# A change to a kernel

A Trainium2 kernel in raw Bass. Each change is traced through the code before it is run; then its result is given, and at the end why.

## The inputs

From the reference program:

~~~python
kernel_name = 'mk_seq_postln_d1_jaxref_r4_55e439'
~~~

The reference program's inputs, by name, type and shape:

~~~text
L0_attn_x: float32 [2, 2048, 256]
L0_attn_Wq: float32 [1024, 256]
L0_attn_Wk: float32 [1024, 256]
L0_attn_Wv: float32 [256, 256]
L0_attn_Wdl: float32 [192, 256]
L0_attn_Wdt: float32 [16, 256]
L0_attn_Wout: float32 [256, 256]
L0_attn_A_log: float32 [16]
L0_attn_dt_bias: float32 [16]
L0_attn_Lp: float32 [16, 12]
L0_attn_ln_g: float32 [256]
L0_attn_ln_b: float32 [256]
L0_ffn_wf: float32 [256, 256]
L0_ffn_uf: float32 [256, 256]
L0_ffn_bf: float32 [256]
L0_ffn_wi: float32 [256, 256]
L0_ffn_ui: float32 [256, 256]
L0_ffn_bi: float32 [256]
L0_ffn_wc: float32 [256, 256]
L0_ffn_uc: float32 [256, 256]
L0_ffn_bc: float32 [256]
L0_ffn_wo: float32 [256, 256]
L0_ffn_uo: float32 [256, 256]
L0_ffn_bo: float32 [256]
L0_ffn_in_c: float32 [256]
~~~

## The kernel

This version passes the check below. Parts that the changes do not touch are left out, as marked.

~~~python
import numpy as np
import concourse.bass as bass
from concourse import mybir
from contextlib import ExitStack
P = 128
F32 = mybir.dt.float32
F32R = mybir.dt.float32r
ALU = mybir.AluOpType
ACT = mybir.ActivationFunctionType
AX = mybir.AxisListType
H = 16
LV = 12
NL = LV + 1
NT = 4096
NC = NT // P
CB = 16
NSG = NC // 2
NG = 4 * NC
NEG = -1.0e30
LN2_64 = 64.0 * float(np.log(2.0))
# ... lines 21 to 39 stand in the diff
        n = s + 13 - d
# ... lines 41 to 49 left out
    sg, j = (s + 9) // 8, (s + 9) % 8
    return [(sg, j)] if 1 <= sg < NSG else []
def chunk_at(s, d):
    return (s - d) // 4 if s >= d and (s - d) % 4 == 0 and (s - d) // 4 < NC else None
# ... lines 54 to 58 left out
        ci, cc = s // 4, (s // 4) % CB
# ... lines 60 to 65 left out
    for sg, j in token_jobs(s):
        if j == 3:
            out += [("cgt", sg, 0)]
    for sg, j in token_jobs(s):
# ... lines 70 to 72 left out
MISC = {}
for _s in STEPS:
    for _job in misc_jobs(_s):
        MISC[_job] = (len(MISC) % 2, len(MISC) // 2)
INTER = {ci: n for n, ci in enumerate([c for c in range(NC) if c % CB])}
STATE = {ci: n for n, ci in enumerate([c for c in range(NC) if c % CB < CB - 1])}
# ... lines 79 to 93 left out
YUSE = {u: n for n, u in enumerate([u for u in UNITS if u[0] == "t" or (u[0] == "o" and u[1] < 16)])}
# ... lines 95 to 101 left out
def program(nc, x, xT, wqk, wtok, wout, wffn, cst, bcv, fv, out):
    ctx = ExitStack()
    with ctx:
        def sb(name, shape, dt=F32):
            return ctx.enter_context(nc.sbuf_tensor(name, shape, dt))
# ... lines 107 to 124 stand in the diff
        lr1 = sb("lr1", [P, 1])
        rs1 = sb("rs1", [P, 1])
# ... lines 127 to 136 left out
        def sb1(name, shape, dt=F32):
            return first.enter_context(nc.sbuf_tensor(name, shape, dt))
        xH, xL = [[sb1(f"{n}{i}", [P, 2, 256], F32R) for i in range(2)] for n in ("xH", "xL")]
# ... lines 140 to 165 stand in the diff
        zr = [sb1(f"zr{i}", [P, 256]) for i in range(2)]
# ... lines 167 to 169 left out
        c1 = [sb(f"c1{i}", [P, 2, 512]) for i in range(2)]
# ... lines 171 to 174 left out
        ident = cs[:, C_ID:C_ID + 128]
# ... lines 176 to 178 left out
        w0 = [t[:, :, :].rearrange("p m t -> p (m t)") for t in (QT[1], KT[1])]
        def kt(ap):
# ... lines 181 to 192 stand in the diff
        a_wh, a_xh, a_ea, a_qk = sem("a_wh"), sem("a_xh"), sem("a_ea"), sem("a_qk")
        a_u, a_l1, a_lw, a_ln = sem("a_u"), sem("a_l1"), sem("a_lw"), sem("a_ln")
        a_dv, a_dec, a_coef = sem("a_dv"), sem("a_dec"), sem("a_coef")
        a_e, a_sd, a_yt = sem("a_e"), sem("a_sd"), sem("a_yt")
# ... lines 197 to 208 stand in the diff
        def wcol(n, mt=None):
            return slice(256 * n + 128 * mt, 256 * n + 128 * mt + 128) if mt is not None else slice(256 * n, 256 * n + 256)
        block = ctx.enter_context(nc.Block())
        @block.sync
        def _(e):
            def load_xt(sg):
# ... lines 215 to 222 stand in the diff
                    e.dma_start(w0[k][:, c], kt(wqk)[:, k, c]).then_inc(l_wq[i], 16)
            load_xt(1)
            for sg in range(NSG):
                e.dma_start(xs[:, 2 * sg:2 * sg + 2, :], xv[:, 2 * sg:2 * sg + 2, :]).then_inc(l_x[sg], 16)
# ... lines 227 to 247 left out
        def _(e):
            def mm(o, a, b, start=True, stop=True):
                return e.matmul(o, a, b, start=start, stop=stop)
            def tr(o, i):
                return e.transpose(o, i, ident)
            def mm3(o, aH, aL, bH, bL, start, stop):
# ... lines 254 to 305 stand in the diff
                        e.wait_ge(m_free[m], u)
                    for q in range(4):
                        t = tr(MB[m][:, 128 * q:128 * q + 128], KT[b][:, 4 * n + q, 128 * c:128 * c + 128])
                    t.then_inc(p_kt, 1)
            def inter(ci):
                cc, c, b = ci % CB, ci % 2, (ci // 2) % 2
                nb = cc.bit_length()
                e.wait_ge(a_sd, 2 * (STATE[ci - 1] + 1))
                for e2 in range(2):
                    m, u = MISC["inter", ci, e2]
                    e.wait_ge(m_free[m], u)
                    for p in range(4):
                        t = mm(MB[m][:, 128 * p:128 * p + 32 * nb], QT[b][:, 4 * e2 + p, 128 * c:128 * c + 128],
                               Sd[:, 4 * e2 + p, :, 0:16 * nb])
                    t.then_inc(p_in, 1)
            def state(ci):
                sg, c, b = ci // 2, ci % 2, (ci // 2) % 2
                m, u = MISC["state", ci, 0]
                e.wait_ge(m_free[m], u)
                km, ku = MISC["keys", ci, 0]
                e.wait_ge(m_free[km], ku + 1)
                km, ku = MISC["keys", ci, 1]
                e.wait_ge(m_free[km], ku + 1)
                e.wait_ge(d_vw, sg + 1)
                for p in range(8):
                    t = mm(MB[m][:, 32 * p:32 * p + 32], Kt[:, 128 * p:128 * p + 128], Vw[b][:, c, 32 * p:32 * p + 32])
                t.then_inc(p_st, 1)
            def out_proj(ci):
# ... lines 334 to 351 stand in the diff
                for c in range(2):
                    m, u = MISC["tok", sg, c]
# ... lines 354 to 359 left out
            def project(sg, j):
# ... lines 361 to 372 left out
                for i in range(2):
                    c = slice(128 * (m0 + i), 128 * (m0 + i) + 128)
                    for k in range(2):
                        t = mm3(Q[:, 256 * i:256 * i + 256], wH[:, k, c], wL[:, k, c], xH[b][:, k, :], xL[b][:, k, :],
# ... lines 377 to 384 stand in the diff
                    for k in range(2):
                        t = mm3(B, c0H[:, k, :], c0L[:, k, :], wH[:, k, c], wL[:, k, c], k == 0, k == 1)
                t.then_inc(p_b0, 1)
            def turn_block(blk, t):
                e.wait_ge(d_x2, 16 * t + 4 * blk + 4)
                for k in range(2):
# ... lines 391 to 401 stand in the diff
                    y.then_inc(p_turn, 1)
# ... lines 403 to 423 left out
            def outputs(n):
# ... lines 425 to 446 left out
                                wH[:, k, wcol(WO)], wL[:, k, wcol(WO)], k == 0, k == 1)
# ... lines 448 to 469 stand in the diff
                for sg, j in project_jobs(s):
# ... lines 471 to 484 left out
        def _(e):
            def act(o, i, f, **kw):
                return e.activation(o, i, f, **kw)
# ... lines 488 to 498 left out
            def project(sg, j):
# ... lines 500 to 506 left out
                if sg == 1 and j == 0:
# ... lines 508 to 514 stand in the diff
                    act(KT[b][:, m0 - 8:m0 - 6, :], src, ACT.Copy).then_inc(a_qk, 1)
            def tokens(sg, j):
                b = sg % 2
                if j == 0:
                    for c in range(2):
                        m, u = MISC["tok", sg, c]
                        e.wait_ge(d_pre, 2 * sg + c + 1)
# ... lines 522 to 530 stand in the diff
                    e.wait_ge(a_u, sg + 1)
                    act(t3[:, :, :], t2[:, :, :], ACT.Ln, bias=1.0).then_inc(a_l1, 1)
# ... lines 533 to 537 left out
                if j == 4:
                    e.wait_ge(d_ll, sg + 1)
                    if sg >= 2:
                        m, u = MISC["state", max(c for c in STATE if c < 2 * sg - 2), 0]
                        e.wait_ge(m_free[m], u + 1)
                        e.wait_ge(d_zr, INTER[2 * sg - 3] + 1)
                    if sg >= 1:
                        e.wait_ge(d_vw, sg)
# ... lines 546 to 567 stand in the diff
                    e.wait_ge(p_kt, 2 * ci + n + 1)
                    if ci - 1 in STATE and n == 0:
                        e.wait_ge(p_st, STATE[ci - 1] + 1)
                    act(Kt[:, 512 * n:512 * n + 512], MB[m][:, :], ACT.Copy).then_inc(m_free[m], 1)
            def state(ci):
                nx = (ci % CB + 1).bit_length()
                if ci in MERGE:
                    e.wait_ge(d_S, MERGE[ci] + 1)
                else:
                    m, u = MISC["state", ci, 0]
                    e.wait_ge(m_free[m], u + 1)
                if ci == 0:
                    e.wait_ge(g_sd0, 1)
                if ci in INTER:
                    e.wait_ge(p_in, 2 * INTER[ci] + 2)
                for e2 in range(2):
                    r = slice(64 * e2, 64 * e2 + 64)
# ... lines 585 to 596 stand in the diff
                    e.wait_ge(p_proj, 8 * NSG)
                act(wH[:, :, wcol(n)], xt[n % 3][:, :, :], ACT.Copy).then_inc(a_wf, 1)
# ... lines 599 to 637 left out
            e.wait_ge(l_wt, 16)
            act(wtH[:, :, :], wt0, ACT.Copy).then_inc(a_wh, 1)
            split_x(0)
# ... lines 641 to 648 stand in the diff
                    split_wq(2 * (s + 15))
# ... lines 650 to 658 left out
                if 0 <= s < NG and s % 4 == 0:
# ... lines 660 to 666 stand in the diff
                for u in units_at(s):
# ... lines 668 to 674 left out
        def _(e):
            made = 0
            def tt(o, a, b, op):
                return e.tensor_tensor(o, a, b, op)
            def stt(o, a, s, b, op0, op1):
                return e.scalar_tensor_tensor(out=o, in0=a, scalar=s, in1=b, op0=op0, op1=op1)
            def split_x(sg):
                e.wait_ge(a_xh, sg + 1)
                if sg >= 2:
# ... lines 684 to 696 stand in the diff
                nb = cc.bit_length()
                n = 8 * nb * 16
# ... lines 699 to 718 left out
                for e2 in range(2):
                    m, u = MISC["inter", ci, e2]
# ... lines 721 to 728 stand in the diff
                cc, sg, c, b = ci % CB, ci // 2, ci % 2, (ci // 2) % 2
                nb, z = cc.bit_length(), ((cc + 1) & -(cc + 1)).bit_length() - 1
# ... lines 731 to 760 left out
            def out_proj(ci):
                nonlocal made
# ... lines 763 to 769 stand in the diff
                e.wait_ge(d_own, made)
                e.bn_aggr(mv1[:, :], st1[:, :]).then_inc(d_mv1, 1)
            def normalise(ci):
                nonlocal made
# ... lines 774 to 783 stand in the diff
                e.bn_stats(st2[:, :], x1[:, :]).then_inc(d_own, 1)
                made += 1
                e.wait_ge(d_own, made)
                e.bn_aggr(mv2[:, :], st2[:, :]).then_inc(d_mv2, 1)
# ... lines 788 to 790 left out
            def tokens(sg, j):
# ... lines 792 to 798 left out
                if j == 1:
# ... lines 800 to 803 left out
                    stt(t1[:, :, :], pre[:, :, :], -1.0, pre[:, :, :], ALU.mult, ALU.max).then_inc(d_abs, 1)
                if j == 2:
                    e.wait_ge(a_u, sg + 1)
# ... lines 807 to 817 stand in the diff
                    made += 1
                if j == 8:
                    e.wait_ge(d_own, made)
                    stt(t3[:, :, :], pre[:, :, :], 0.0, t3[:, :, :], ALU.max, ALU.add).then_inc(d_own, 1)
                    made += 1
                    sp4 = t3[:, :, :].rearrange("p c (h l) -> p c h l", l=NL)
# ... lines 824 to 830 stand in the diff
                if j == 3:
                    m, u = MISC["cgt", sg, 0]
# ... lines 833 to 860 stand in the diff
                        m, u = MISC["tok", sg, c]
                        e.wait_ge(m_free[m], u + 1)
# ... lines 863 to 891 stand in the diff
                tt(d1, banks[1][:, 0:256].rearrange("p (n t) -> p n t", t=128), bc(ident, 1, 2), ALU.mult).then_inc(d_own, 1)
# ... lines 893 to 950 left out
            def out_norm(n):
# ... lines 952 to 957 left out
                e.tensor_scalar(xs[:, n, :], xs[:, n, :], mv3[:, n, 0:1], rs3[:, n:n + 1], ALU.subtract,
                                ALU.mult).then_inc(d_out, 1)
            e.wait_ge(a_wh, 1)
            tt(wtL[:, :, :], wt0, wtH[:, :, :], ALU.subtract).then_inc(d_wl, 1)
# ... lines 962 to 969 stand in the diff
                    i = 2 * (s + 15)
                    c = slice(512 * i, 512 * i + 512)
# ... lines 972 to 988 left out
                if 0 <= s < NG and s % 4 == 1 and s // 4 in INTER:
# ... lines 990 to 1040 stand in the diff
                tt(lr, var, cs[:, C_EPS:C_EPS + 1].broadcast_to([P, n]), ALU.add).then_inc(g_own, 1)
                made += 1
                e.wait_ge(g_own, made)
                tt(rs, lr, cs[:, C_HALF:C_HALF + 1].broadcast_to([P, n]), ALU.pow).then_inc(done, 1)
            def gates(blk, t, mt):
# ... lines 1046 to 1051 left out
                elif blk < 3:
# ... lines 1053 to 1055 left out
                    tt(c2L[y][:, mt, :], gb[mt][1][:, :], c2H[y][:, mt, :], ALU.subtract).then_inc(g_c2l, 1)
            def outputs(n):
                e.wait_ge(a_hh, n + 1)
# ... lines 1059 to 1064 stand in the diff
            for s in STEPS:
# ... lines 1066 to 1078 left out
                for u in units_at(s):
                    if u[0] == "g":
                        gates(*u[1:])
                    elif u[0] == "o":
                        if u[1] < 16:
                            outputs(u[1])
                        if 0 <= u[1] - 1 < 16:
# ... lines 1086 to 1105 stand in the diff
    c = np.zeros((P, C_END), np.float32)
# ... lines 1107 to 1110 left out
    def level(a, b):
# ... lines 1112 to 1130 stand in the diff
def kernel(**a):
# ... lines 1132 to 1140 left out
    fv = np.concatenate([np.stack([f["f_bf"], f["f_bi"], f["f_bc"]], 1).reshape(2, P, 3).transpose(1, 0, 2).reshape(P, 6),
                         f["f_in_c"].reshape(2, P).T], 1)
    data = {
        "x": x,
# ... lines 1145 to 1151 stand in the diff
        "fv": fv,
# ... lines 1153 to 1160 left out
~~~

## The check

Each version is built for the chip and then run in the instruction-level simulator with its race detector on. The run must end, and the outputs must be finite and agree with the reference within bounds. A version can fail by a data race, a semaphore race, a deadlock, NaN or inf, wrong values, a read of memory that it has not written, or a refusal by the build. The simulator fills memory that was never written with NaN and refuses most reads of bytes that still belong to an earlier tile. The race detector takes semaphore waits and drains, with what follows from them, as order. Queue order serves between TensorE's matmuls and transposes, except in the row-tile case below; on another engine it does not order a compute instruction's write after an earlier compute instruction's read, whatever the distance. It also counts as data races, when nothing orders them, two engines on one PSUM bank and 32-partition quadrant, reads included; two matmuls from different row tiles of one tiling mode into one bank and quadrant; and two Pool instructions in which different Q7 cores both read or both write the same 16 partitions, the cores being counted from each operand's start partition. A wait on an engine's compute instruction covers its earlier compute instructions. Most reads of SBUF or PSUM bytes last written under another tensor's name are refused, padding included.

## Change 1, to the kernel above

~~~diff
--- before.py
+++ after.py
@@ -21,19 +21,17 @@
 TINY = 2.0 ** -64
 EPS = 1e-5
 C_TRI, C_ONE, C_ID = 0, 128, 256
-C_MC, C_MF, C_NC, C_NF, C_OWN, C_EPS = 384, 408, 488, 496, 512, 520
-C_HALF, C_END = 521, 522
+C_M8, C_EPS, C_HALF, C_AT, C_CT = 384, 416, 417, 418, 930
+C_END = 1442
 B_LP, B_BI, B_AL, B_G, B_B, B_BO = 0, 208, 416, 432, 688, 944
 B_END = 1200
 WF, WI, WC, UF, UI, UC, WO, UO = range(8)
-def heads_of(g):
-    return [8 * (g // 2) + (g % 2) + 2 * i for i in range(4)]
 def bc(ap, axis, n):
     shape = list(ap.shape)
     shape.insert(axis, n)
     return ap.unsqueeze(axis).broadcast_to(shape)
 STEPS = range(-17, NG + 13)
-FIRST_FFN = NG + 2
+FIRST_FFN = NG + 3
 def token_jobs(s):
     out = []
     for d, j in ((11, 7), (0, 0), (0, 1), (1, 2), (3, 8), (4, 3), (5, 4), (6, 5)):
@@ -107,18 +105,17 @@
         def sem(name):
             return ctx.enter_context(nc.semaphore(name))
         banks = [ctx.enter_context(nc.psum_tensor(f"bank{i}", [P, 512], F32)) for i in range(8)]
-        PB, XB, YB, MB = banks[1:3], banks[3], banks[4:6], banks[6:8]
+        XP, YB, MB = banks[1:5], banks[5], banks[6:8]
         xs = sb("xs", [P, NC, 256])
         wH, wL = [sb(n, [P, 2, 2048], F32R) for n in ("wH", "wL")]
         wtH, wtL = [sb(n, [P, 2, 464], F32R) for n in ("wtH", "wtL")]
         xt = [sb(f"xt{i}", [P, 2, 256]) for i in range(3)]
         wo = sb("wo", [P, 2, 256])
-        cs = sb("cs", [P, C_END])
+        cs = sb("cs", [P, C_CT])
         bv = sb("bv", [P, B_END])
         fvs = sb("fvs", [P, 8])
         yt = sb("yt", [P, 256])
         oo = sb("oo", [P, 256])
-        nn = sb("nn", [P, 256])
         x1 = sb("x1", [P, 256])
         st1 = sb("st1", [P, 6])
         mv1 = sb("mv1", [P, 2])
@@ -140,26 +137,24 @@
         QT = [sb1(f"QT{i}", [P, 8, 256]) for i in range(2)]
         KT = [sb1(f"KT{i}", [P, 8, 256]) for i in range(2)]
         Kt = sb1("Kt", [P, 1024])
-        V = [sb1(f"V{i}", [P, 2, 528]) for i in range(3)]
+        V = [sb1(f"V{i}", [P, 2, 384]) for i in range(3)]
         Vw = [sb1(f"Vw{i}", [P, 2, 256]) for i in range(2)]
         pre = sb1("pre", [P, 2, 208])
-        t1, t2, t3, t4, t5 = [sb1(f"t{i}", [P, 2, 208]) for i in range(1, 6)]
+        t1, t2, t3, t4 = [sb1(f"t{i}", [P, 2, 208]) for i in range(1, 5)]
         ll = sb1("ll", [P, 2, 208])
         eA = sb1("eA", [P, H])
-        gg = sb1("gg", [P, 2, H])
-        cgt = sb1("cgt", [P, 2, 2 * H])
-        ncg = [sb1(f"ncg{i}", [P, 2, H]) for i in range(2)]
+        ng = sb1("ng", [P, 2, 4, 32])
+        cgt = sb1("cgt", [P, 320])
         dcol = sb1("dcol", [P, 2, H])
         dv = sb1("dv", [P, 2, H])
         dec = [sb1(f"dec{i}", [P, 2, 8]) for i in range(2)]
         coef = [sb1(f"coef{i}", [P, 2, H, 4]) for i in range(2)]
-        lfp = sb1("lfp", [P, 1280])
-        lcp = sb1("lcp", [P, 384])
-        Lf = [sb1(f"Lf{i}", [P, H, 16]) for i in range(4)]
-        Lc = [sb1(f"Lc{i}", [P, H, 8]) for i in range(4)]
-        X = [sb1(f"X{i}", [P, 512]) for i in range(3)]
-        E = [sb1(f"E{i}", [P, 512]) for i in range(2)]
-        W = [sb1(f"W{i}", [P, 512]) for i in range(2)]
+        prod = sb1("prod", [P, H, 8, 4])
+        C = sb1("C", [P, 2, H, 32])
+        CT = [sb1(f"CT{i}", [P, 512]) for i in range(2)]
+        AT = [sb1(f"AT{i}", [P, 4, 128]) for i in range(2)]
+        E = sb1("E", [P, H, 128])
+        W = sb1("W", [P, H, 128])
         S = sb1("S", [P, 8, 4, 16])
         Sd = sb1("Sd", [P, 8, 2, 64])
         zt = sb1("zt", [P, 1024])
@@ -181,12 +176,12 @@
             return ap.rearrange("(k p) n -> p k n", p=P)
         xv = x.rearrange("(n p) d -> p n d", p=P)
         ov = out.rearrange("(t n p) d -> p t n d", t=2, p=P)
-        l_wt, l_cst, l_wo, l_out = sem("l_wt"), sem("l_cst"), sem("l_wo"), sem("l_out")
+        l_wt, l_cst, l_wo, l_out, l_c = sem("l_wt"), sem("l_cst"), sem("l_wo"), sem("l_out"), sem("l_c")
         l_wq = [sem(f"l_wq{i}") for i in range(4)]
         l_xt = [sem(f"l_xt{i}") for i in range(3)]
         l_x = [sem(f"l_x{i}") for i in range(NSG)]
         p_tok, p_proj, p_cg = sem("p_tok"), sem("p_proj"), sem("p_cg")
-        p_sc, p_xt, p_y, p_kt = sem("p_sc"), sem("p_xt"), sem("p_y"), sem("p_kt")
+        p_sc, p_x, p_y, p_kt = sem("p_sc"), sem("p_x"), sem("p_y"), sem("p_kt")
         p_in, p_st, p_yt, p_op = sem("p_in"), sem("p_st"), sem("p_yt"), sem("p_op")
         g_v0 = sem("g_v0")
         p_b0, p_turn, p_gate, p_o = sem("p_b0"), sem("p_turn"), sem("p_gate"), sem("p_o")
@@ -197,12 +192,13 @@
         a_wf, a_c0, a_yh, a_g = sem("a_wf"), sem("a_c0"), sem("a_yh"), sem("a_g")
         a_c1, a_c2, a_hh = sem("a_c1"), sem("a_c2"), sem("a_hh")
         d_own, d_wl, d_xl, d_pre, d_abs = sem("d_own"), sem("d_wl"), sem("d_xl"), sem("d_pre"), sem("d_abs")
-        d_gg, d_tm, d_ll, d_vw, d_L = sem("d_gg"), sem("d_tm"), sem("d_ll"), sem("d_vw"), sem("d_L")
+        d_gg, d_tm, d_ll, d_vw = sem("d_gg"), sem("d_tm"), sem("d_ll"), sem("d_vw")
+        d_red, d_ct = sem("d_red"), sem("d_ct")
         d_w, d_zr, d_S = sem("d_w"), sem("d_zr"), sem("d_S")
         d_oo, d_mv1, d_nn, d_mv2, d_x2 = [sem(n) for n in ("d_oo", "d_mv1", "d_nn", "d_mv2", "d_x2")]
         d_b0, d_y, d_c1, d_c2 = sem("d_b0"), [sem("d_y0"), sem("d_y1")], sem("d_c1"), sem("d_c2")
         d_c2l, d_mv3, d_out = sem("d_c2l"), sem("d_mv3"), sem("d_out")
-        g_own, g_wl, g_sd0, g_x, g_prod = sem("g_own"), sem("g_wl"), sem("g_sd0"), sem("g_x"), sem("g_prod")
+        g_own, g_wl, g_sd0, g_at, g_prod, g_ng = [sem(n) for n in ("g_own", "g_wl", "g_sd0", "g_at", "g_prod", "g_ng")]
         g_rs1, g_x1, g_rs2 = sem("g_rs1"), sem("g_x1"), sem("g_rs2")
         g_wf, g_c0, g_c1l, g_c2l, g_hh, g_rs3 = [sem(n) for n in ("g_wf", "g_c0", "g_c1l", "g_c2l", "g_hh", "g_rs3")]
         m_free = [sem("m_free0"), sem("m_free1")]
@@ -215,8 +211,10 @@
                 e.dma_start(xt[sg % 3][:, :, :], kt(xT)[:, :, 256 * sg:256 * sg + 256]).then_inc(l_xt[sg % 3], 16)
             e.dma_start(wt0, kt(wtok)).then_inc(l_wt, 16)
             load_xt(0)
-            for o, i in ((cs, cst), (bv, bcv), (fvs, fv)):
+            for o, i in ((cs, cst[:, 0:C_CT]), (bv, bcv), (fvs, fv)):
                 e.dma_start(o[:, :], i).then_inc(l_cst, 16)
+            for c in range(2):
+                e.dma_start(C[:, c, :, :].rearrange("p h l -> p (h l)"), cst[:, C_CT:C_END]).then_inc(l_c, 16)
             for i in (0, 2, 1, 3):
                 for k in range(2):
                     c = slice(512 * i, 512 * i + 512)
@@ -254,52 +252,55 @@
                 mm(o, aH, bH, start, False)
                 mm(o, aH, bL, False, False)
                 return mm(o, aL, bH, False, stop)
-            def scores(G):
-                ci, g, i = G // 4, G % 4, G % 2
-                sg, c, b = ci // 2, ci % 2, (ci // 2) % 2
-                hs = heads_of(g)
-                r = 64 * (hs[0] % 2)
-                if G >= 2:
-                    e.wait_ge(d_w, G - 1)
-                if c == 0 and g == 0:
-                    e.wait_ge(a_qk, 8 * sg + 8)
-                for n, h in enumerate(hs):
-                    m = mm(PB[i][:, 128 * n:128 * n + 128], KT[b][r:r + 64, h // 2, 128 * c:128 * c + 128],
-                           QT[b][r:r + 64, h // 2, 128 * c:128 * c + 128])
+            def exponents(ci):
+                b = ci % 2
+                e.wait_ge(d_ct, ci + 1)
+                e.wait_ge(g_at, ci + 1)
+                if ci:
+                    e.wait_ge(d_w, 4 * ci)
+                for j in range(4):
+                    for q in range(4):
+                        r = slice(32 * q, 32 * q + 32)
+                        m = e.matmul(XP[q][:, :].rearrange("p (h t) -> p h t", h=H)[:, :, 8 * j:8 * j + 8], AT[b][r, j, :],
+                                     CT[b][r, :].rearrange("p (h t) -> p h t", h=H)[:, :, 8 * j:8 * j + 8],
+                                     start=True, stop=True, tile_position=(32 * q, 0))
+                m.then_inc(p_x, 1)
+            def scores(ci, u):
+                c, b = ci % 2, (ci // 2) % 2
+                e.wait_ge(a_e, 4 * ci + 2 * u + 2)
+                for n in range(8):
+                    r, j, q = 64 * (n % 2), n // 2, 4 * u + n // 2
+                    m = mm(XP[2 * u + n % 2][:, 128 * j:128 * j + 128], KT[b][r:r + 64, q, 128 * c:128 * c + 128],
+                           QT[b][r:r + 64, q, 128 * c:128 * c + 128])
                 m.then_inc(p_sc, 1)
-            def turn_x(G):
-                e.wait_ge(g_x, G + 1)
-                if G:
-                    e.wait_ge(a_e, G)
-                for n in range(4):
-                    m = tr(XB[:, 128 * n:128 * n + 128], X[G % 3][:, 128 * n:128 * n + 128])
-                m.then_inc(p_xt, 1)
-            def weigh(G):
-                ci, g, i = G // 4, G % 4, G % 2
+            def weigh(ci, u):
                 sg, c = ci // 2, ci % 2
-                e.wait_ge(d_w, G + 1)
-                if g == 0:
-                    m, u = MISC["tok", sg, c]
-                    e.wait_ge(m_free[m], u + 1)
-                    if ci >= 2:
-                        e.wait_ge(d_oo, ci - 1)
+                e.wait_ge(d_w, 4 * ci + 2 * u + 2)
+                if u == 0:
+                    m, n = MISC["tok", sg, c]
+                    e.wait_ge(m_free[m], n + 1)
+                    if ci:
+                        e.wait_ge(d_oo, ci)
                     if ci == 0:
                         e.wait_ge(g_v0, 3)
-                k, odd = g // 2, g % 2
-                for n, h in enumerate(heads_of(g)):
-                    v = 32 * h if odd else 32 * h + 16
-                    y = e.matmul(YB[ci % 2][32 * n:32 * n + 32, 128 * k:128 * k + 128], V[sg % 3][:, c, v:v + 32],
-                                 W[i][:, 128 * n:128 * n + 128], start=not odd, stop=bool(odd) and ci % CB == 0,
-                                 tile_position=(0, 32 * n), skip_group_check=True)
+                for o in range(2):
+                    for n in range(4):
+                        h = 8 * u + 4 * o + n
+                        v = 192 * u + 48 * n + 16 * o
+                        y = e.matmul(YB[32 * n:32 * n + 32, 128 * u:128 * u + 128], V[sg % 3][:, c, v:v + 32],
+                                     W[:, h, :], start=u == 0 and o == 0, stop=False,
+                                     tile_position=(0, 32 * n), skip_group_check=True)
                 y.then_inc(p_y, 1)
             def add_inter(ci):
                 e.wait_ge(d_zr, INTER[ci] + 1)
                 for k in range(2):
-                    y = e.matmul(YB[ci % 2][:, 128 * k:128 * k + 128], zr[ci % 2][:, 128 * k:128 * k + 128], ident,
+                    y = e.matmul(YB[:, 128 * k:128 * k + 128], zr[ci % 2][:, 128 * k:128 * k + 128], ident,
                                  start=False, stop=True, skip_group_check=True)
                 y.then_inc(p_yt, 1)
             def keys(ci):
                 c, b = ci % 2, (ci // 2) % 2
+                if c == 0:
+                    e.wait_ge(a_qk, 8 * (ci // 2) + 8)
                 for n in range(2):
                     m, u = MISC["keys", ci, n]
                     if u:
@@ -334,18 +335,20 @@
                 e.wait_ge(a_yt, ci + 1)
                 if ci == 0:
                     e.wait_ge(l_wo, 16)
-                if ci == NC - 1:
-                    e.wait_ge(d_y[1], 2)
                 for k in range(2):
-                    t = mm(YB[ci % 2][:, 256:512], yt[:, 128 * k:128 * k + 128], wo[:, k, :], k == 0, k == 1)
+                    t = mm(YB[:, 256:512], yt[:, 128 * k:128 * k + 128], wo[:, k, :], k == 0, k == 1)
                 t.then_inc(p_op, 1)
             def decays(sg):
                 m, u = MISC["cgt", sg, 0]
                 e.wait_ge(d_gg, sg + 1)
                 e.wait_ge(m_free[m], u)
-                g2 = gg[:, :, :].rearrange("p c h -> p (c h)")
+                g2 = ng[:, :, 0, 0:H]
                 mm(MB[m][:, 0:32], cs[:, C_TRI:C_TRI + 128], g2)
-                mm(MB[m][:, 32:64], cs[:, C_ONE:C_ONE + 128], g2).then_inc(p_cg, 1)
+                mm(MB[m][:, 32:64], cs[:, C_ONE:C_ONE + 128], g2)
+                for c in range(2):
+                    t = mm(MB[m][:, 64 + 128 * c:192 + 128 * c], ng[:, c, :, :].rearrange("p q h -> p (q h)"),
+                           cs[:, C_TRI:C_TRI + 128])
+                t.then_inc(p_cg, 1)
             def tokens(sg):
                 b = sg % 2
                 e.wait_ge(d_xl, sg + 1)
@@ -377,8 +380,7 @@
                                 k == 0, k == 1)
                 t.then_inc(p_proj, 1)
             def first_bias():
-                e.wait_ge(d_w, NG)
-                e.wait_ge(a_e, NG)
+                e.wait_ge(d_w, 4 * NC)
                 e.wait_ge(g_wf, 8)
                 e.wait_ge(g_c0, 1)
                 for B, c in ((banks[0][:, :], slice(256 * UF, 256 * UF + 512)), (banks[1][:, 0:256], wcol(UC))):
@@ -391,11 +393,7 @@
                     use = YUSE["t", blk, t]
                     if use:
                         e.wait_ge(d_y[k], use)
-                    elif k == 0:
-                        e.wait_ge(d_oo, NC - 1)
-                    else:
-                        e.wait_ge(a_yt, NC)
-                    if use == 2 and k == 1:
+                    elif k == 1:
                         e.wait_ge(d_oo, NC)
                     for q in range(4):
                         y = tr(banks[4 + k][:, 128 * q:128 * q + 128], xs[:, 16 * t + 4 * blk + q, 128 * k:128 * k + 128])
@@ -448,22 +446,28 @@
                 m.then_inc(p_o, 1)
             e.wait_ge(l_cst, 48)
             for s in STEPS:
-                if 0 <= s < NG:
-                    scores(s)
-                if 0 <= s - 2 < NG:
-                    weigh(s - 2)
-                if 0 <= s < NG and s % 4 == 0:
-                    keys(s // 4)
-                if 0 <= s < NG and s % 4 == 1 and (s // 4) % CB:
-                    inter(s // 4)
-                if 0 <= s < NG and s % 4 == 2 and (s // 4) % CB < CB - 1:
-                    state(s // 4)
-                if (ci := chunk_at(s, 5)) is not None and ci in INTER:
-                    add_inter(ci)
-                if (ci := chunk_at(s, 7)) is not None:
-                    out_proj(ci)
-                if 0 <= s < NG:
-                    turn_x(s)
+                ci, n = s // 4, s % 4
+                if 0 <= ci < NC and n == 0:
+                    exponents(ci)
+                if (c1 := chunk_at(s, 4)) is not None:
+                    weigh(c1, 1)
+                    if c1 in INTER:
+                        add_inter(c1)
+                if 0 <= ci < NC:
+                    if n == 0:
+                        keys(ci)
+                    if n == 1:
+                        scores(ci, 0)
+                        if ci in INTER:
+                            inter(ci)
+                    if n == 2:
+                        scores(ci, 1)
+                        if ci in STATE:
+                            state(ci)
+                    if n == 3:
+                        weigh(ci, 0)
+                if (c1 := chunk_at(s, 6)) is not None:
+                    out_proj(c1)
                 for sg, j in token_jobs(s):
                     if j == 3:
                         decays(sg)
@@ -508,7 +512,7 @@
                     e.wait_ge(d_wl, 5)
                     e.wait_ge(g_wl, 4)
                 if sg >= 2 and j == 0:
-                    e.wait_ge(p_sc, 8 * (sg - 2) + 8)
+                    e.wait_ge(p_sc, 4 * (sg - 2) + 4)
                 if q:
                     act(QT[b][:, m0:m0 + 2, :], src, ACT.Copy, scale=0.125).then_inc(a_qk, 1)
                 else:
@@ -522,9 +526,11 @@
                         if sg < 3 and c == 0:
                             e.wait_ge(g_v0, sg + 1)
                         if sg >= 3 and c == 0:
-                            e.wait_ge(p_y, 8 * (sg - 3) + 8)
-                        act(V[sg % 3][:, c, 16:528].rearrange("p (h d) -> p h d", d=32)[:, :, 0:16],
-                            MB[m][:, 0:256].rearrange("p (h d) -> p h d", d=16), ACT.Copy).then_inc(m_free[m], 1)
+                            e.wait_ge(p_y, 4 * (sg - 3) + 4)
+                        for u in range(2):
+                            v = act(V[sg % 3][:, c, 192 * u:192 * u + 192].rearrange("p (n o d) -> p o n d", n=4, o=3)[:, 0:3:2],
+                                    MB[m][:, 128 * u:128 * u + 128].rearrange("p (o n d) -> p o n d", o=2, n=4), ACT.Copy)
+                        v.then_inc(m_free[m], 1)
                 if j == 1:
                     e.wait_ge(d_abs, sg + 1)
                     act(t2[:, :, :], t1[:, :, :], ACT.Exp, scale=-1.0).then_inc(a_u, 1)
@@ -546,22 +552,16 @@
                     act(dv[:, :, :], dcol[:, :, :], ACT.Exp).then_inc(a_dv, 1)
                     for e2 in range(2):
                         r = slice(64 * e2, 64 * e2 + 64)
-                        act(dec[b][r, :, :], cgt[r, 1, :].rearrange("p (c q e) -> p c q e", c=2, e=2)[:, :, :, e2],
-                            ACT.Exp).then_inc(a_dec, 1)
+                        act(dec[b][r, :, :], cgt[r, 32:64].rearrange("p (c q e) -> p c q e", c=2, e=2)[:, :, :, e2],
+                            ACT.Exp, scale=-1.0).then_inc(a_dec, 1)
                     act(coef[b][:, :, :, :].rearrange("p c h b -> p (c h) b"),
                         ll[:, :, :].rearrange("p c (h l) -> p (c h) l", l=NL)[:, :, 8:12], ACT.Exp).then_inc(a_coef, 1)
-            def exps(G):
-                ci, g, i = G // 4, G % 4, G % 2
-                sg, c, b = ci // 2, ci % 2, (ci // 2) % 2
-                e.wait_ge(p_xt, G + 1)
-                if g == 0 and c == 0:
-                    e.wait_ge(d_ll, sg + 1)
-                if G >= 2:
-                    e.wait_ge(d_w, G - 1)
-                for n, h in enumerate(heads_of(g)):
-                    x = act(E[i][:, 128 * n:128 * n + 128], XB[:, 128 * n:128 * n + 128], ACT.Exp,
-                            bias=ncg[b][:, c, h:h + 1])
-                x.then_inc(a_e, 1)
+            def exps(ci):
+                e.wait_ge(p_x, ci + 1)
+                if ci:
+                    e.wait_ge(d_w, 4 * ci)
+                for q in range(4):
+                    act(E[:, :, 32 * q:32 * q + 32], XP[q][:, :].rearrange("p (h t) -> p h t", h=H), ACT.Exp).then_inc(a_e, 1)
             def keys(ci):
                 for n in range(2):
                     m, u = MISC["keys", ci, n]
@@ -585,12 +585,12 @@
                     act(Sd[r, :, e2, 0:16 * nx], S[r, :, 0:nx, :].rearrange("p q b d -> p q (b d)"),
                         ACT.Copy).then_inc(a_sd, 1)
             def turn_y(ci):
-                e.wait_ge(p_y, 4 * ci + 4)
+                e.wait_ge(p_y, 2 * ci + 2)
                 if ci in INTER:
                     e.wait_ge(p_yt, INTER[ci] + 1)
                 if ci:
                     e.wait_ge(p_op, ci)
-                act(yt[:, :], YB[ci % 2][:, 0:256], ACT.Copy).then_inc(a_yt, 1)
+                act(yt[:, :], YB[:, 0:256], ACT.Copy).then_inc(a_yt, 1)
             def split_ffn(n):
                 e.wait_ge(l_xt[n % 3], wf_landed(n))
                 if n == 0:
@@ -641,8 +641,8 @@
             e.wait_ge(l_cst, 48)
             act(eA[:, :], bv[:, B_AL:B_AL + H], ACT.Exp).then_inc(a_ea, 1)
             for s in STEPS:
-                if 0 <= s < NG:
-                    exps(s)
+                if 0 <= s < NG and s % 4 == 0:
+                    exps(s // 4)
                 if (sg := split_x_at(s)) is not None:
                     split_x(sg)
                 if s in (-15, -14):
@@ -660,7 +660,7 @@
                     keys(s // 4)
                 if 0 <= s < NG and s % 4 == 2 and s // 4 in STATE:
                     state(s // 4)
-                if (ci := chunk_at(s, 6)) is not None:
+                if (ci := chunk_at(s, 5)) is not None:
                     turn_y(ci)
                 for sg, j in token_jobs(s):
                     tokens(sg, j)
@@ -684,13 +684,15 @@
                     e.wait_ge(p_proj, 8 * (sg - 2) + 8)
                 i = sg % 2
                 tt(xL[i][:, :, :], xt[sg % 3][:, :, :], xH[i][:, :, :], ALU.subtract).then_inc(d_xl, 1)
-            def weights(G):
-                i = G % 2
-                e.wait_ge(p_sc, G + 1)
-                e.wait_ge(a_e, G + 1)
-                if G >= 2:
-                    e.wait_ge(p_y, G - 1)
-                tt(W[i][:, :], PB[i][:, :], E[i][:, :], ALU.mult).then_inc(d_w, 1)
+            def weights(ci, u):
+                e.wait_ge(p_sc, 2 * ci + u + 1)
+                e.wait_ge(a_e, 4 * ci + 4)
+                if ci:
+                    e.wait_ge(p_y, 2 * ci + u - 1)
+                for o in range(2):
+                    hs = slice(8 * u + o, 8 * u + 8, 2)
+                    tt(W[:, hs, :], XP[2 * u + o][:, :].rearrange("p (h t) -> p h t", h=4), E[:, hs, :],
+                       ALU.mult).then_inc(d_w, 1)
             def inter(ci):
                 nonlocal made
                 cc, sg, c, b = ci % CB, ci // 2, ci % 2, (ci // 2) % 2
@@ -721,8 +723,8 @@
                     e.wait_ge(m_free[m], u + 1)
                 if ci - 2 in INTER:
                     e.wait_ge(p_yt, INTER[ci - 2] + 1)
-                e.tensor_reduce(zr[ci % 2][:, :].rearrange("p (h d) -> p h d", d=16),
-                                zt[:, 0:16 * nb * 16].rearrange("p (h b d) -> p h d b", h=H, d=16), AX.X,
+                e.tensor_reduce(zr[ci % 2][:, :].rearrange("p (k n o d) -> p k o n d", k=2, n=4, o=2),
+                                zt[:, 0:16 * nb * 16].rearrange("p (k o n b d) -> p k o n d b", k=2, o=2, n=4, d=16), AX.X,
                                 ALU.add).then_inc(d_zr, 1)
             def state(ci):
                 nonlocal made
@@ -763,7 +765,7 @@
                 e.wait_ge(p_op, ci + 1)
                 if ci % 2 == 0:
                     e.wait_ge(l_x[ci // 2], 16)
-                tt(oo[:, :], YB[ci % 2][:, 256:512], xs[:, ci, :], ALU.add).then_inc(d_oo, 1)
+                tt(oo[:, :], YB[:, 256:512], xs[:, ci, :], ALU.add).then_inc(d_oo, 1)
                 e.wait_ge(d_oo, ci + 1)
                 e.bn_stats(st1[:, :], oo[:, :]).then_inc(d_own, 1)
                 made += 1
@@ -774,10 +776,10 @@
                 e.wait_ge(g_rs1, ci + 1)
                 if ci:
                     e.wait_ge(g_x1, ci)
-                stt(nn[:, :], oo[:, :], mv1[:, 0:1], bv[:, B_G:B_G + 256], ALU.subtract, ALU.mult).then_inc(d_own, 1)
+                stt(oo[:, :], oo[:, :], mv1[:, 0:1], bv[:, B_G:B_G + 256], ALU.subtract, ALU.mult).then_inc(d_own, 1)
                 made += 1
                 e.wait_ge(d_own, made)
-                stt(nn[:, :], nn[:, :], rs1[:, 0:1], bv[:, B_B:B_B + 256], ALU.mult, ALU.add).then_inc(d_nn, 1)
+                stt(oo[:, :], oo[:, :], rs1[:, 0:1], bv[:, B_B:B_B + 256], ALU.mult, ALU.add).then_inc(d_nn, 1)
             def outer_stats(ci):
                 nonlocal made
                 e.wait_ge(g_x1, ci + 1)
@@ -807,11 +809,11 @@
                     e.tensor_scalar(t1[:, :, :], t2[:, :, :], 1.0, None, ALU.add).then_inc(d_own, 1)
                     made += 1
                     e.wait_ge(d_own, made)
-                    stt(t5[:, :, :], t1[:, :, :], -1.0, t2[:, :, :], ALU.add, ALU.subtract).then_inc(d_own, 1)
+                    stt(t1[:, :, :], t1[:, :, :], -1.0, t2[:, :, :], ALU.add, ALU.subtract).then_inc(d_own, 1)
                     made += 1
                     e.wait_ge(d_own, made)
                     e.wait_ge(a_lw, sg + 1)
-                    tt(t4[:, :, :], t4[:, :, :], t5[:, :, :], ALU.mult).then_inc(d_own, 1)
+                    tt(t4[:, :, :], t4[:, :, :], t1[:, :, :], ALU.mult).then_inc(d_own, 1)
                     made += 1
                     e.wait_ge(d_own, made)
                     tt(t3[:, :, :], t3[:, :, :], t4[:, :, :], ALU.subtract).then_inc(d_own, 1)
@@ -824,7 +826,9 @@
                     e.wait_ge(d_own, made)
                     if sg == 0:
                         e.wait_ge(a_ea, 1)
-                    stt(gg[:, :, :], sp4[:, :, :, LV], -1.0, bc(eA[:, :], 1, 2), ALU.mult, ALU.mult).then_inc(d_gg, 1)
+                        e.wait_ge(g_ng, 1)
+                    tt(ng[:, :, :, 0:H], bc(sp4[:, :, :, LV], 2, 4), eA[:, :].unsqueeze(1).unsqueeze(1).broadcast_to([P, 2, 4, H]),
+                       ALU.mult).then_inc(d_gg, 1)
                     e.tensor_scalar(t1[:, :, :], t3[:, :, :], TINY, None, ALU.max).then_inc(d_tm, 1)
                     e.tensor_scalar(t4[:, :, :], pre[:, :, :], LN2_64, 0.0, ALU.add, ALU.min).then_inc(d_own, 1)
                     made += 1
@@ -833,28 +837,29 @@
                     e.wait_ge(p_cg, sg + 1)
                     if sg:
                         e.wait_ge(a_dec, 2 * sg)
-                    e.tensor_copy(cgt[:, :, :].rearrange("p a n -> p (a n)"), MB[m][:, 0:64]).then_inc(m_free[m], 1)
+                        e.wait_ge(g_at, 2 * sg)
+                    e.tensor_copy(cgt[:, :], MB[m][:, 0:320]).then_inc(m_free[m], 1)
                 if j == 4:
                     m, u = MISC["cgt", sg, 0]
-                    cg = cgt[:, 0, :].rearrange("p (c h) -> p c h", c=2)
-                    tot = cgt[:, 1, :].rearrange("p (c h) -> p c h", c=2)
+                    cg = cgt[:, 0:32].rearrange("p (c h) -> p c h", c=2)
+                    tot = cgt[:, 32:64].rearrange("p (c h) -> p c h", c=2)
                     e.wait_ge(m_free[m], u + 1)
                     e.wait_ge(a_ln, sg + 1)
                     if sg >= 1:
                         e.wait_ge(g_prod, 2 * sg)
                         e.wait_ge(a_coef, sg)
-                    if sg >= 2:
-                        e.wait_ge(a_e, 8 * (sg - 2) + 8)
-                    e.tensor_scalar(ncg[b][:, :, :], cg, -1.0, None, ALU.mult).then_inc(d_own, 1)
-                    tt(dcol[:, :, :], tot, cg, ALU.subtract).then_inc(d_own, 1)
-                    made += 2
+                        e.wait_ge(d_ct, 2 * sg)
+                    tt(dcol[:, :, :], cg, tot, ALU.subtract).then_inc(d_own, 1)
+                    made += 1
+                    tt(t2[:, :, :], t2[:, :, :], t4[:, :, :], ALU.add).then_inc(d_own, 1)
+                    made += 1
                     e.wait_ge(d_own, made)
-                    tt(t2[:, :, :], t2[:, :, :], t4[:, :, :], ALU.add).then_inc(d_own, 1)
-                    made += 1
-                    e.wait_ge(d_own, made)
-                    tt(ll[:, :, :].rearrange("p c (h l) -> p (c h) l", l=NL),
-                       t2[:, :, :].rearrange("p c (h l) -> p (c h) l", l=NL), bc(cgt[:, 0, :], 2, NL),
-                       ALU.add).then_inc(d_ll, 1)
+                    t2v = t2[:, :, :].rearrange("p c (h l) -> p (c h) l", l=NL)
+                    tt(C[:, :, :, 24:28].rearrange("p c h l -> p (c h) l"), t2v[:, :, 4:8], bc(cgt[:, 0:32], 2, 4),
+                       ALU.subtract).then_inc(d_own, 1)
+                    made += 1
+                    tt(ll[:, :, :].rearrange("p c (h l) -> p (c h) l", l=NL), t2v, bc(cgt[:, 0:32], 2, NL),
+                       ALU.subtract).then_inc(d_ll, 1)
                 if j == 5:
                     e.wait_ge(a_dv, sg + 1)
                     for c in range(2):
@@ -863,29 +868,27 @@
                     if sg >= 2:
                         e.wait_ge(p_st, STATE[max(c for c in STATE if c < 2 * sg - 2)] + 1)
                     for c in range(2):
-                        w = tt(Vw[b][:, c, :].rearrange("p (h d) -> p h d", d=16),
-                               V[sg % 3][:, c, 16:528].rearrange("p (h d) -> p h d", d=32)[:, :, 0:16],
-                               bc(dv[:, c, :], 2, 16), ALU.mult)
+                        for u in range(2):
+                            w = tt(Vw[b][:, c, 128 * u:128 * u + 128].rearrange("p (o n d) -> p o n d", o=2, n=4),
+                                   V[sg % 3][:, c, 192 * u:192 * u + 192].rearrange("p (n o d) -> p o n d", n=4, o=3)[:, 0:3:2],
+                                   bc(dv[:, c, 8 * u:8 * u + 8].rearrange("p (o n) -> p o n", o=2), 3, 16), ALU.mult)
                     w.then_inc(d_vw, 1)
-            def reduce_levels(ci):
+            def turn_levels(ci):
                 nonlocal made
-                n = ci % 4
+                c = ci % 2
                 e.wait_ge(g_prod, ci + 1)
-                if ci >= 4:
-                    e.wait_ge(g_x, 4 * (ci - 4) + 4)
-                e.tensor_reduce(Lf[n][:, :, :], lfp[:, :].rearrange("p (h s l) -> p h s l", h=H, s=16), AX.X,
-                                ALU.add).then_inc(d_own, 1)
-                e.tensor_reduce(Lc[n][:, :, :], lcp[:, :].rearrange("p (h s l) -> p h s l", h=H, s=8), AX.X,
-                                ALU.add).then_inc(d_own, 1)
-                made += 2
+                if ci < 2:
+                    e.wait_ge(l_c, 32)
+                e.tensor_reduce(C[:, c, :, 16:24], prod[:, :, :, :], AX.X, ALU.max).then_inc(d_red, 1)
+                e.wait_ge(d_red, ci + 1)
+                if ci >= 2:
+                    e.wait_ge(p_x, ci - 1)
                 e.wait_ge(d_own, made)
-                tt(Lf[n][:, :, :], Lf[n][:, :, :], bc(cs[:, C_NF:C_NF + 16], 1, H), ALU.add).then_inc(d_L, 1)
-                tt(Lc[n][:, :, :], Lc[n][:, :, :], bc(cs[:, C_NC:C_NC + 8], 1, H), ALU.add).then_inc(d_L, 1)
+                e.transpose(CT[c][:, :], C[:, c, :, :].rearrange("p h l -> p (h l)")).then_inc(d_ct, 1)
             def first_bias():
                 nonlocal made
-                e.wait_ge(p_y, NG)
-                e.wait_ge(a_e, NG)
-                e.wait_ge(g_x, NG)
+                e.wait_ge(p_y, 2 * NC)
+                e.wait_ge(p_x, NC)
                 e.wait_ge(p_b0, 1)
                 d0, d1 = [t[:, :].rearrange("p (n t) -> p n t", t=128) for t in (hh[0], cu[0])]
                 tt(d0, banks[0][:, :].rearrange("p (n t) -> p n t", t=128), bc(ident, 1, 4), ALU.mult).then_inc(d_own, 1)
@@ -962,8 +965,10 @@
             split_x(0)
             e.wait_ge(l_cst, 48)
             for s in STEPS:
-                if 0 <= s - 1 < NG:
-                    weights(s - 1)
+                if 0 <= s < NG and s % 4 in (1, 2):
+                    weights(s // 4, s % 4 - 1)
+                if (ci := chunk_at(s, 6)) is not None:
+                    out_proj(ci)
                 if (sg := split_x_at(s)) is not None:
                     split_x(sg)
                 if s in (-15, -14):
@@ -990,51 +995,37 @@
                     inter(s // 4)
                 if 0 <= s < NG and s % 4 == 2 and s // 4 in STATE:
                     state(s // 4)
-                if (ci := chunk_at(s, 8)) is not None:
-                    out_proj(ci)
                 for sg, j in token_jobs(s):
                     tokens(sg, j)
-                if (ci := chunk_at(s, 9)) is not None:
+                if (ci := chunk_at(s, 7)) is not None:
                     normalise(ci)
+                if (ci := chunk_at(s, 8)) is not None:
+                    outer_stats(ci)
                 if (ci := chunk_at(s, 10)) is not None:
-                    outer_stats(ci)
-                if (ci := chunk_at(s, 12)) is not None:
                     outer_norm(ci)
                 for sg, j in token_jobs(s):
                     if j in (5, 7):
-                        reduce_levels(2 * sg + (j - 5) // 2)
+                        turn_levels(2 * sg + (j - 5) // 2)
         @block.gpsimd
         def _(e):
             made = 0
             def tt(o, a, b, op):
                 return e.tensor_tensor(o, a, b, op)
-            def exponents(G):
-                nonlocal made
-                ci, g, i = G // 4, G % 4, G % 3
-                h0 = heads_of(g)[0]
-                x4 = X[i][:, :].rearrange("p (h b s) -> p h b s", h=4, b=8)
-                if g == 0:
-                    e.wait_ge(d_L, 2 * ci + 2)
-                if G >= 3:
-                    e.wait_ge(p_xt, G - 2)
-                tt(x4, bc(Lf[ci % 4][:, h0:h0 + 7:2, :], 2, 8),
-                   cs[:, C_OWN:C_OWN + 8].unsqueeze(1).unsqueeze(3).broadcast_to([P, 4, 8, 16]), ALU.mult).then_inc(g_own, 1)
-                made += 1
-                e.wait_ge(g_own, made)
-                tt(x4, x4, bc(Lc[ci % 4][:, h0:h0 + 7:2, :], 3, 16), ALU.add).then_inc(g_x, 1)
-            def products(sg, c):
-                nonlocal made
+            def levels(sg, c):
+                ci = 2 * sg + c
+                if ci >= 2:
+                    e.wait_ge(p_x, ci - 1)
+                m, u = MISC["cgt", sg, 0]
+                e.wait_ge(m_free[m], u + 1)
+                tt(AT[c][:, :, :], cs[:, C_AT:C_AT + 512].rearrange("p (j s) -> p j s", j=4),
+                   bc(cgt[:, 64 + 128 * c:192 + 128 * c], 1, 4), ALU.add).then_inc(g_at, 1)
                 l3 = ll[:, c, :].rearrange("p (h l) -> p h l", l=NL)
                 if c == 0:
                     e.wait_ge(d_ll, sg + 1)
-                if 2 * sg + c:
-                    e.wait_ge(d_L, 2 * (2 * sg + c))
-                tt(lfp[:, :].rearrange("p (h s l) -> p h s l", h=H, s=16), bc(l3[:, :, 0:5], 2, 16),
-                   bc(cs[:, C_MF:C_MF + 80].rearrange("p (s l) -> p s l", l=5), 1, H), ALU.mult).then_inc(g_own, 1)
-                made += 1
-                e.wait_ge(g_own, made)
-                tt(lcp[:, :].rearrange("p (h s l) -> p h s l", h=H, s=8), bc(l3[:, :, 5:8], 2, 8),
-                   bc(cs[:, C_MC:C_MC + 24].rearrange("p (s l) -> p s l", l=3), 1, H), ALU.mult).then_inc(g_prod, 1)
+                if ci:
+                    e.wait_ge(d_red, ci)
+                tt(prod[:, :, :, :], bc(l3[:, :, 0:4], 2, 8),
+                   bc(cs[:, C_M8:C_M8 + 32].rearrange("p (s l) -> p s l", l=4), 1, H), ALU.add).then_inc(g_prod, 1)
             def root(rs, lr, var, done):
                 nonlocal made
                 n = list(var.shape)[1]
@@ -1059,6 +1050,7 @@
                 dst = xs[:, n:n + 17:16, :]
                 tt(dst, dst, hh[n % 2][:, :].rearrange("p (t n) -> p t n", t=2), ALU.add).then_inc(g_hh, 1)
             e.memset(Sd[:, :, :, :], 0.0).then_inc(g_sd0, 1)
+            e.memset(ng[:, :, :, :], 0.0).then_inc(g_ng, 1)
             for v in V:
                 e.memset(v[:, :, :], 0.0).then_inc(g_v0, 1)
             e.wait_ge(l_cst, 48)
@@ -1086,20 +1078,18 @@
                             n = u[1] - 1
                             e.wait_ge(d_mv3, 2 * n + 2)
                             root(rs3[:, n:n + 17:16], lr3[:, n:n + 17:16], mv3[:, n:n + 17:16, 1], g_rs3)
-                if 0 <= s + 2 < NG:
-                    exponents(s + 2)
-                if (ci := chunk_at(s, 8)) is not None:
+                if (ci := chunk_at(s, 6)) is not None:
                     e.wait_ge(d_mv1, ci + 1)
                     root(rs1[:, :], lr1[:, :], mv1[:, 1:2], g_rs1)
                 for sg, j in token_jobs(s):
                     if j in (5, 7):
-                        products(sg, (j - 5) // 2)
-                if (ci := chunk_at(s, 9)) is not None:
+                        levels(sg, (j - 5) // 2)
+                if (ci := chunk_at(s, 7)) is not None:
                     e.wait_ge(d_nn, ci + 1)
                     if ci % 2 == 0:
                         e.wait_ge(l_x[ci // 2], 16)
-                    tt(x1[:, :], nn[:, :], xs[:, ci, :], ALU.add).then_inc(g_x1, 1)
-                if (ci := chunk_at(s, 10)) is not None:
+                    tt(x1[:, :], oo[:, :], xs[:, ci, :], ALU.add).then_inc(g_x1, 1)
+                if (ci := chunk_at(s, 8)) is not None:
                     e.wait_ge(d_mv2, ci + 1)
                     root(rs2[:, :], lr2[:, :], mv2[:, 1:2], g_rs2)
 def constants():
@@ -1112,19 +1102,24 @@
         v = a ^ b
         return int(v).bit_length()
     for p in range(P):
-        for b in range(8):
-            k = p // 16
-            if b < k:
-                c[p, C_MC + 3 * b + level(k, b) - 1] = 1.0
-            if b > k:
-                c[p, C_NC + b] = NEG
-            if b == k:
-                c[p, C_OWN + b] = 1.0
-        for s in range(16):
-            if s <= p % 16:
-                c[p, C_MF + 5 * s + level(p % 16, s)] = 1.0
-            else:
-                c[p, C_NF + s] = NEG
+        for s in range(8):
+            for l in range(4):
+                c[p, C_M8 + 4 * s + l] = 0.0 if s <= p % 8 and level(p % 8, s) == l else NEG
+    a = np.zeros((4, 32, 4, 16, 8), np.float32)
+    for q in range(4):
+        for j in range(4):
+            k = 4 * q + j
+            a[q, 16:24, j, k, :] = np.eye(8)
+            for b in range(16):
+                if b < k:
+                    a[q, 23 + level(k, b), j, b, :] = 1.0
+                if b > k:
+                    a[q, 28, j, b, :] = NEG
+    c[:, C_AT:C_AT + 512] = a.reshape(P, 512)
+    r = np.zeros((H, 32), np.float32)
+    r[:, 0:16] = np.eye(H)
+    r[:, 28] = 1.0
+    c[:, C_CT:C_CT + 512] = r.reshape(-1)
     c[:, C_EPS] = EPS
     c[:, C_HALF] = -0.5
     return c
@@ -1145,7 +1140,7 @@
         "xT": x.T,
         "wqk": np.concatenate([f["Wq"], f["Wk"]], 0).T,
         "wtok": np.concatenate([f["Wv"], dlt], 0).T,
-        "wout": f["Wout"].T,
+        "wout": f["Wout"].T.reshape(2, 2, 4, 16, 256).transpose(0, 2, 1, 3, 4).reshape(256, 256),
         "wffn": np.stack([f["f_" + n].T for n in ("wf", "wi", "wc", "uf", "ui", "uc", "wo", "uo")], 1),
         "cst": constants(),
         "bcv": np.broadcast_to(row, (P, B_END)),
~~~

### Trace

1. Hunks in order.
 - Constants: C_M8..C_END 1442, FIRST_FFN = NG+3.
 - Banks: XP = banks 1-4, YB = bank 5, MB = 6-7. `cs` is 930 wide, `nn` is gone.
 - SBUF: V 384 wide; new ng, cgt [P,320], prod, C, CT, AT, and whole E and W.
 - Semaphores: l_c, p_x, d_red, d_ct, g_at, g_ng added; p_xt, d_L, g_x removed.
 - Sync queue: cst in two parts, C filled twice by DMA on l_c.
 - TensorE: exponents, scores, weigh, keys wait, out_proj, decays, schedule.
 - ScalarE: V layout, dec sign, exps, turn_y.
 - VectorE: weights, zr order, oo in place, jobs 2/8/3/4/5, turn_levels.
 - Pool: levels, ng memset, x1.
 - Host: constants, wout permutation.

2. Algebra of the exponents. The DVE transpose works on 32×32 blocks, so CT[32q+l, 32h+t] = C[32q+t, h, l]. Rows 0-15 are the identity against the cumulative positive gate of the key. Rows 16-23 select the key inside the same block of 8. Rows 24-27 hold levels 4..7, reached by `23 + level(k, b)` with level 1..4. Row 28 is 1 against NEG. For k=5, b=4 the level is 1, giving row 24, which is t2v level 4, correct for distance bit length 4. ng rows 16-31 are zero from the memset, so `AT` adds nothing there. The sign is cg(s) - cg(t) + log weight. Values close.

3. Row tiles and banks. Exponents write rows 32q into XP[q], one bank per row tile. Scores put even heads (rows 0-63) in XP[2u] and odd heads (rows 64-127) in XP[2u+1]. No two row tiles share a bank at once. Reuse: scores(ci,0) waits a_e ≥ 4ci+2, after exps of banks 0 and 1 of XP; scores(ci,1) waits 4ci+4. The next exponents wait d_w ≥ 4ci, and each weights call adds 2, so four per chunk. At ci=31 that is 124. Closed.

4. W and E. weights(ci,0) waits p_y ≥ 2ci-1, which is weigh(ci-1,0), the reader of heads 0-7; u=1 waits 2ci. exps waits d_w ≥ 4ci before writing E. Both close.

5. YB accumulation. On TensorE the order is weigh(ci,0) at step 4ci+3, weigh(ci,1) and add_inter at 4ci+4, out_proj(ci) at 4ci+6, weigh(ci+1,0) at 4ci+7. The Trainium skill (PSUM page) says first_mm clears the bank's bits per written quadrant. out_proj's start falls after turn_y has read (`a_yt`), and weigh(ci+1,0) starts afresh in each quadrant. u=1 has no start: its columns have clear bits, so o=0 overwrites and o=1 adds. weigh waits d_oo ≥ ci, so VectorE has left the bank. The V slots (data, zero, data) give partition 32n+16o+d, and wout's transpose (u,n,o,d) and zr's (k n o d) match it. Closed.

6. Could the pipeline deadlock? Token jobs put job 5 at 8sg-7 and job 7 at 8sg-2; exponents(2sg) stands at 8sg and (2sg+1) at 8sg+4. Pool levels(ci) waits p_x ≥ ci-1: for ci=2sg that is exponents at 8sg-8, earlier than 8sg-7; for c=1 at 8sg-4, earlier than 8sg-2. weigh(ci,0) at 4ci+3 needs out_proj(ci-1): ScalarE turn_y at 4ci+1, TensorE and VectorE at 4ci+2. weights(ci,1), before it on VectorE, needs scores(ci,1), which stands before out_proj on TensorE. No cycle appears.

7. cgt and ng reuse. Job 3 of sg waits a_dec ≥ 2sg and g_at ≥ 2sg. a_dec comes from ScalarE after its d_ll wait, so VectorE's own reads of cgt are covered too. ng at job 8 of sg follows the p_cg wait in job 3 of sg-1. The first ng write waits g_ng. QT/KT: keys, inter and scores all precede p_sc = 4(sg-2)+4. keys carries the moved a_qk wait and precedes scores. Closed.

8. oo in place: g_rs1 depends on d_mv1, so bn_stats has read oo. out_proj(ci+1) at 4ci+10 comes after outer_stats(ci) at 4ci+8, which waits g_x1 ≥ ci+1, the Pool reader. Closed.

9. Who writes C, and in what order? First writer: `e.dma_start(C[:, c, :, :]..., cst[:, C_CT:C_END]).then_inc(l_c, 16)`. It writes all 512 columns of each half, columns 24-27 of every head included (zeros there). The reduce write of 16:24 in turn_levels is behind `if ci < 2: e.wait_ge(l_c, 32)`. The other writer is job 4: `tt(C[:, :, :, 24:28]..., t2v[:, :, 4:8], bc(cgt[:, 0:32], 2, 4), ALU.subtract)`. For sg=0 that runs at step -8, one step before turn_levels(0) at -7.

10. Is that first write ordered after the DMA? Its waits at sg=0 are m_free[m] ≥ u+1, a_ln ≥ 1 and d_own. The `if sg >= 1` group does not apply. m_free goes back to job 3, p_cg, d_gg; a_ln goes back to ScalarE and token projections. Those reach l_wt, l_xt, l_cst and perhaps l_wq. l_cst ≥ 48 counts the three cs/bv/fvs transfers, not C's. l_c is a new name, so no unchanged omitted line can wait on it; the only wait printed is in turn_levels, later on the same queue.

11. Could a wait on a later DMA of the Sync queue, l_wq, cover C's transfer? The Trainium skill (DMA page) says that completion is not FIFO per issuing engine and that only the full count means that all data landed. So it likely does not cover it. If so, the two writes of C[:, :, :, 24:28] are unordered; landing late, the DMA would replace levels 4..7 by zeros for chunks 0 and 1.

12. Later trips: at sg=1 the write follows d_ct ≥ 2, behind the l_c wait. Only the first trip is open, and it occurs on every schedule.

13. Remaining: the zr reduce has out pattern k,o,n,d (four free dims) and an input of k,o,n,d,b. k,o,n merge to one stride in the input. Whether the builder merges them is not shown; this is a possible refusal, not an established one. The tail: turn_block k=0 lost its own wait on bank 4, whose last reader is weights(31,1). first_bias waits d_w ≥ 4·NC, though the line that places it before turn_block is omitted. FIRST_FFN = NG+3 stands after out_proj(31) at NG+2. Space changes: about 33.8 KiB added against 33.2 KiB removed, small.

14. Weighing: the arithmetic, banks and pipeline close. The unordered pair, the C-filling DMA against VectorE's job 4 write at sg=0, holds on every schedule and no printed wait closes it. The pattern rank of the zr reduce is second and uncertain. The forecast is a data race on C.

Verdict before the run: it fails with a data race (chance of passing: 13 in 100).

### Result

The version passed the check. It also gave the right result on a Trainium2 chip.

## Why change 1 passed

A near version failed with a data race:

~~~text
RaceCondition: Single-core race (core 0)
READ(KT1) without proper synchronization with prior op WRITE(KT1) which is Activation instruction #611, but this READ is only synchronized with Activation instructions through #610.
Prior Instruction I-7517 : ACT Activation wait:S[p_proj]>=128 out=[dt.float32@KT1_set+1536:[[2048, 128], [1, 512]]] in=[dt.float32@bank0_set:[[512, 128], [1, 512]], 0, 1, 0] func=ActivationFunctionType.Copy  update:S[a_qk]++1
[cut]
~~~

From that version to this one:

~~~diff
--- before.py
+++ after.py
@@ -267,8 +267,6 @@
                 m.then_inc(p_x, 1)
             def scores(ci, u):
-                sg, c, b = ci // 2, ci % 2, (ci // 2) % 2
+                c, b = ci % 2, (ci // 2) % 2
                 e.wait_ge(a_e, 4 * ci + 2 * u + 2)
-                if c == 0 and u == 0:
-                    e.wait_ge(a_qk, 8 * sg + 8)
                 for n in range(8):
                     r, j, q = 64 * (n % 2), n // 2, 4 * u + n // 2
@@ -302,4 +300,6 @@
             def keys(ci):
                 c, b = ci % 2, (ci // 2) % 2
+                if c == 0:
+                    e.wait_ge(a_qk, 8 * (ci // 2) + 8)
                 for n in range(2):
                     m, u = MISC["keys", ci, n]
~~~

The near version's message fits the moved `a_qk` wait. The late write is KT1+1536, six blocks of 256, released by `p_proj` >= 128 = 8*16: the last key copy for sg 15. There TensorE issued `keys(ci)` at n == 0, while `e.wait_ge(a_qk, 8 * sg + 8)` stood in `scores`, now issued at n == 1. The unnamed READ is likely a transpose in `keys(30)`, ordered only through #610. This version waits for `a_qk` >= 128 in `keys` first, and `scores` follows on the same queue. The old kernel was protected because `scores` at g == 0 waited before `keys`.

The place the forecast blamed is the C fill. No printed wait on `l_c` precedes the job 4 write at sg 0. The likely protection in the checker is a later load of the same queue, since by the DMA page each SDMA engine's increment lands only after that engine's earlier writes: Sync issues the `w0` loads on `l_wq` after the C loads, both over 128 partitions, and the weight splits at steps -15 and -14 consume `w0` well before step -8. Those split waits are left out, so this is an inference. The Trainium skill's DMA page does say that completion is not FIFO per issuing engine, but its example is a later k = 1 DMA after a k = 16 one; here both span 128 partitions and use all 16 engines. The chip run gave the right result, but does not prove that order guaranteed.

The trace in hindsight. The forecast was wrong. Step 11 rejected any cover from `l_wq` by the DMA page alone, and step 12 called the pair open "on every schedule". The same page's statement that an SDMA engine's semaphore increment lands only after every earlier write from that engine was never tested for the Sync queue. The printed order, C fills first and then `e.dma_start(w0[k][:, c], ...).then_inc(l_wq[i], 16)`, together with the weight splits at s in (-15, -14), pointed to a later load being consumed before the write at -8. Step 10's claim that the only relevant wait is the one on `l_c` was therefore too strong for the checker. As a hardware concern, the same page text supports the cover through `l_wq`; a late landing was not run.

Step 7 did close the risk that the near version exposes. Step 13 raised the rank of the zr reduce as a possible refusal; the build accepted it. Its bank 4 question met no report either, though the line placing `first_bias` is omitted.

To carry over. When work is reordered so that another reader comes first on a queue, check that the producer wait moved to that reader. For a new DMA fill without its own early wait, look for a waited full count of a later DMA on the same queue that uses at least the fill's SDMA engines.
